# A change to a kernel

A Trainium2 kernel in raw Bass. Each change is traced through the code before it is run; then its result is given, and at the end why.

## The inputs

From the reference program:

~~~python
kernel_name = 'mk_flamingo_gated_d1_seqx_r8_055a3b'
~~~

The reference program's inputs, by name, type and shape:

~~~text
x: float32 [4, 256, 256]
ctx_2048: float32 [4, 256, 256]
g_xattn: float32 [1]
g_ffn: float32 [1]
L0_xattn_ln_w: float32 [256]
L0_xattn_ln_b: float32 [256]
L0_xattn_wq: float32 [2048, 256]
L0_xattn_wq_scale: float32 []
L0_xattn_q_in_scale: float32 [256]
L0_xattn_wqx: float32 [2048, 256]
L0_xattn_wqx_scale: float32 []
L0_xattn_qx_in_scale: float32 [256]
L0_xattn_wk: float32 [1024, 256]
L0_xattn_wk_scale: float32 []
L0_xattn_k_in_scale: float32 [256]
L0_xattn_wv: float32 [1024, 256]
L0_xattn_wv_scale: float32 []
L0_xattn_v_in_scale: float32 [256]
L0_xattn_w_kv_x: float32 [2048, 256]
L0_xattn_qln_w: float32 [128]
L0_xattn_qln_b: float32 [128]
L0_xattn_kln_w: float32 [128]
L0_xattn_kln_b: float32 [128]
L0_xattn_qxln_w: float32 [128]
L0_xattn_qxln_b: float32 [128]
L0_xattn_kxln_w: float32 [128]
L0_xattn_kxln_b: float32 [128]
L0_xattn_wproj: float32 [256, 4096]
L0_xattn_proj_w_scale: float32 []
L0_xattn_proj_in_scale: float32 []
L0_xattn_proj_smooth: float32 [4096]
L0_ffn_w_gate: float32 [256, 8]
L0_ffn_w1: float32 [8, 256, 512]
L0_ffn_w3: float32 [8, 256, 512]
L0_ffn_w2: float32 [8, 512, 256]
~~~

## The kernel

This version passes the check below. Parts that the changes do not touch are left out, as marked.

~~~python
from contextlib import ExitStack
import concourse.bass as bass
from concourse import mybir
P = 128
F32, F32R = mybir.dt.float32, mybir.dt.float32r
BF16, F16, I16 = mybir.dt.bfloat16, mybir.dt.float16, mybir.dt.int16
ALU = mybir.AluOpType
ACT = mybir.ActivationFunctionType
AX = mybir.AxisListType.X
EPS = 1e-5
FP8_MAX = 448.0
GRID = 2.0 ** -8
CLIP = FP8_MAX * GRID
ROUND7 = 1.5 * 2.0 ** 23 * 2.0 ** 7
WHOLE = 1.5 * 2.0 ** 23
C_LNW, C_LNB, C_INS, C_HLN, C_SMOOTH, C_SCAL = 0, 2, 4, 12, 20, 52
N_COLS = 60
S_WQ, S_WQX, S_WK, S_WV, S_PROJ, S_PIN, S_GX, S_GF = range(8)
def attention(nc, x, ctxT, wT, wkvT, wpT, cols, eye, acc, attn_gate, ident, col, half, spare, row_norm):
    B, S, H = x.shape
    T = B * S
    NT = T // P
    KT = H // P
    ST = S // P
    D = P
    G = 8
    BLK = 8 * D
    NC_C = 6
    HC = 2 * S
    es = ExitStack()
    with es:
        def sb(name, shape, dt=F32):
            return es.enter_context(nc.sbuf_tensor(name, shape, dt))
        def sem(name):
            return es.enter_context(nc.semaphore(name))
        def bank(name):
            return es.enter_context(nc.psum_tensor(name, [P, 512], F32))
        inv_in = sb("inv_in", [P, 8])
        inv_smooth = sb("inv_smooth", [P, 32])
# ... lines 40 to 53 stand in the diff
        w_raw = spare[:].rearrange("p (k c) -> p k c", k=KT)
        x1 = spare[:].rearrange("p (t h) -> p t h", t=NT)
        x1_stat6 = sb("x1_stat6", [P, NT, 6])
        x1_mv = sb("x1_mv", [P, NT, 2])
        x1_rstd = sb("x1_rstd", [P, NT])
        w_sum = sb("w_sum", [P, KT, NC_C])
        w_scale = sb("w_scale", [P, KT, 8])
        w_mean = sb("w_mean", [P, KT, NC_C])
        w_ring = sb("w_ring", [P, 2, 2, KT, BLK], F32R)
# ... lines 63 to 72 stand in the diff
        v_lo = sb("v_lo", [P, B, ST, 2 * D], F32R)
# ... lines 74 to 80 stand in the diff
        y16 = sb("y16", [P, 2, 2 * S], F16)
        cq = sb("cq", [P, 2, 2, 2 * S], F32R)
        gate = sb("gate", [P, 4])
        pj_a, pj_b = bank("pj_a"), bank("pj_b")
# ... lines 85 to 95 stand in the diff
        wp_hi_done, wp_ready = sem("wp_hi_done"), sem("wp_ready")
        pj_done, stats_ready, var_eps, rstd_ready, normq_done, normkv_done = (
            sem("pj_done"), sem("stats_ready"), sem("var_eps"), sem("rstd_ready"),
            sem("normq_done"), sem("normkv_done"))
        tq_done, aff_done, qhi_done, khi_done, ksplit_done, qsplit_done, xsplit_done = (
            sem("tq_done"), sem("aff_done"), sem("qhi_done"), sem("khi_done"), sem("ksplit_done"),
            sem("qsplit_done"), sem("xsplit_done"))
        scores_done, max_done, exp_done, rsum_ready, probs_ready = (
            sem("scores_done"), sem("max_done"), sem("exp_done"), sem("rsum_ready"), sem("probs_ready"))
# ... lines 105 to 120 stand in the diff
            return not isinstance(unit, int) or unit < U
        def later(g, par, b, by):
            n = b + by
            return (g + n // B, (par + n // B) % 2, n % B)
        block = es.enter_context(nc.Block())
        def steps(eng, step):
            for g in range(G):
                for b in range(B):
                    step(g, g % 2, b)
        @block.sync
        def _(sp):
# ... lines 132 to 134 left out
            def load_w(g):
                for blk, src, at, n in ((0, wq_v, g * 2 * D, 2), (2, wq_v, g * 2 * D + 2 * G * D, 2),
                                        (4, wq_v, g * D + 4 * G * D, 1), (7, wq_v, g * D + 5 * G * D, 1),
                                        (5, wkv_v, g * D, 1), (6, wkv_v, g * D + G * D, 1)):
                    sp.dma_start(w_raw[:, :, blk * D:(blk + n) * D],
                                 src[:, :, bass.ds(at, n * D)]).then_inc(w_loaded, 16)
            def load_wp(g):
# ... lines 142 to 152 stand in the diff
                sp.sem_inc(sync_gate, 1)
                load_w(g)
                sp.wait_ge(wp_ready, g)
                sp.sem_inc(sync_gate, 1)
                load_wp(g)
            sp.wait_ge(w_ready, G)
            sp.dma_start(x1, x.rearrange("b (s p) h -> p (b s) h", p=P)).then_inc(x_reloaded, 16)
        @block.tensor
        def _(pe):
            def project_q(v, par, b, st, to=pj_a, free=None):
                n = 2 * v + st if free is None else free
                t0 = (b * ST + st) * P
                if above(n, 0):
                    pe.wait_ge(normq_done, n)
                for typ, c0 in ((0, 0), (1, 2 * D)):
                    for i, (k, part) in enumerate(((0, 0), (0, 1), (1, 0), (1, 1))):
                        m = pe.matmul(to[:, c0:c0 + 2 * D], xq[:, typ, k, t0:t0 + P],
                                      w_ring[:, par, part, k, c0:c0 + 2 * D], start=i == 0, stop=i == 3)
                m.then_inc(pj_done, 1)
            def project_kv(v, par, b, st, to=pj_b, free=None):
                n = 2 * v + st if free is None else free
                t0 = (b * ST + st) * P
                if above(n, 0):
                    pe.wait_ge(normkv_done, n)
                for typ, c0, o0 in ((2, 4 * D, 0), (3, 7 * D, 3 * D)):
                    for i, (k, part) in enumerate(((0, 0), (0, 1), (1, 0), (1, 1))):
                        pe.matmul(to[:, o0:o0 + D], xq[:, typ, k, t0:t0 + P],
                                  w_ring[:, par, part, k, c0:c0 + D], start=i == 0, stop=i == 3)
                trio = [(k, c, part) for k in range(KT) for c, part in ((ctx_hi, 0), (ctx_hi, 1), (ctx_lo, 0))]
                for i, (k, c, part) in enumerate(trio):
                    m = pe.matmul(to[:, D:3 * D], c[:, k, t0:t0 + P], w_ring[:, par, part, k, 5 * D:7 * D],
                                  start=i == 0, stop=i == len(trio) - 1)
                m.then_inc(pj_done, 1)
# ... lines 186 to 201 left out
            def turn_probs(u, a, st):
                f = 4 * u + 2 * a + st
                pe.wait_ge(probs_ready, f + 1)
                if above(f, 0):
                    pe.wait_ge(ptlo_done, f)
                for kt in range(ST):
                    for h in range(2):
# ... lines 209 to 223 stand in the diff
                if above(2 * u + a, 0):
                    pe.wait_ge(o_read, 2 * u + a)
                vc = (1 - a) * D
                trio = [(kt, l, r) for kt in range(ST) for l, r in ((v_hi, pt_hi), (v_lo, pt_hi), (v_hi, pt_lo))]
                for i, (kt, l, r) in enumerate(trio):
                    m = pe.matmul(o_bank[:], l[:, b, kt, vc:vc + D],
# ... lines 230 to 232 left out
            def out_project(g, par, b, u, st):
                if st == 0:
# ... lines 235 to 237 left out
                    if above(u, 0):
                        pe.wait_ge(acc_read, u)
                n = 0
                for a in range(2):
                    for h in range(2):
                        for part in range(2):
                            m = pe.matmul(acc_bank[:, st * H:(st + 1) * H],
                                          cq[:, b % 2, a, h * S + st * P:h * S + (st + 1) * P],
                                          wp_ring[:, par, part, 2 * a + h, :], start=n == 0, stop=n == 7)
# ... lines 247 to 272 stand in the diff
                bh = later(g, par, b, 1)[2]
                g1, p1, b1 = later(g, par, b, -1)
                g2, p2, b2 = later(g, par, b, -2)
                if above(u, 0):
                    turn_probs(u - 1, 1, 0)
                scores(u, b, 0, 0)
# ... lines 279 to 284 stand in the diff
                    project_q(u + 2, pv, bv, 0)
                if above(u, 0):
                    turn_probs(u - 1, 1, 1)
                if below(u + 2):
                    project_kv(u + 2, pv, bv, 0)
                if above(u, 1):
# ... lines 291 to 315 left out
        def _(act):
            def square_q(v, st, src=pj_a):
                act.wait_ge(pj_done, 2 * (2 * v + st) + 1)
# ... lines 319 to 321 left out
            def square_kv(v, b, st, src=pj_b):
                act.wait_ge(pj_done, 2 * (2 * v + st) + 2)
# ... lines 324 to 326 left out
                if st == 0 and above(v, B - 1):
                    act.wait_ge(pv_done, 2 * v - 2 * B + 2)
                act.copy(v_hi[:, b, st, :], src[:, 2 * D:4 * D]).then_inc(stats_ready, 1)
            def exps(u, a, st):
                f = 4 * u + 2 * a + st
                act.wait_ge(max_done, f + 1)
                if above(f, 1):
                    act.wait_ge(pt_done, f - 1)
                for h in range(2):
                    e = act.activation(probs[:, st, h * S:(h + 1) * S], s_bank[st][:, h * S:(h + 1) * S], ACT.Exp,
                                       bias=nmax[:, st, h:h + 1], accum_out=psumm[:, st, h:h + 1])
                e.then_inc(exp_done, 1)
            def probs_hi(u, a, st):
# ... lines 340 to 350 stand in the diff
                n = 2 * u + a
                act.wait_ge(pv_done, n + 1)
                if not isinstance(n, int):
                    act.sem_inc(act_gate, 1)
                if above(n, 1):
                    act.wait_ge(clip_done, n - 1)
                    if not isinstance(n, int):
                        act.sem_inc(act_gate, 1)
                for h in range(2):
                    m = act.activation(y_bf[:, a, h * S:(h + 1) * S], o_bank[:, h * S:(h + 1) * S], ACT.Copy,
# ... lines 361 to 388 stand in the diff
                    act.wait_ge(stats_ready, n)
                if n >= 2:
# ... lines 391 to 409 stand in the diff
                    c = 2 * b + place if g > 0 else (b - 1) * 9 + 2 * place
                    for n in ((c,) if g > 0 else (c, c + 1)):
                        if 0 <= n < 4:
                            weights_hi(g + 1, (g + 1) % 2, n)
            def step(g, par, b):
                u = 4 * g + b
                bv = (b + 2) % B
# ... lines 417 to 448 left out
        def _(dve):
            def head_bc(r, n):
                return r.rearrange("p (n o) -> p n o", o=1).broadcast_to([P, n, D])
            def normalise_q(v, b, st, src=pj_a):
                dve.wait_ge(rstd_ready, 2 * v + st + 1)
                dve.tensor_tensor(qn[:, b % 2, st, 0:4 * D].rearrange("p (n d) -> p n d", d=D),
                                  src[:].rearrange("p (n d) -> p n d", d=D), head_bc(rstd[:, st, 0:4], 4),
                                  ALU.mult).then_inc(normq_done, 1)
            def normalise_kv(v, b, st, src=pj_b):
                dve.wait_ge(rstd_ready, 2 * v + st + 1)
                dve.tensor_tensor(qn[:, b % 2, st, 4 * D:6 * D].rearrange("p (n d) -> p n d", d=D),
                                  src[:, 0:2 * D].rearrange("p (n d) -> p n d", d=D),
                                  head_bc(rstd[:, st, 4:6], 2), ALU.mult)
                dve.tensor_tensor(v_lo[:, b, st, :], src[:, 2 * D:4 * D], v_hi[:, b, st, :].bitcast(F32),
                                  ALU.subtract).then_inc(normkv_done, 1)
            def split_heads(u, b, i):
                c = slice(*((0, HC), (2 * HC, 3 * HC), (HC, 2 * HC))[i])
                if i == 1:
                    dve.wait_ge(aff_done, 3 * u + 2)
                    dve.tensor_copy(qk_hi[:, b % 2, c], qk[:, c]).then_inc(khi_done, 1)
                    dve.wait_ge(khi_done, u + 1)
                else:
                    dve.wait_ge(qhi_done, 2 * u + 1 + i // 2)
                dve.tensor_tensor(qk_lo[:, b % 2, c], qk[:, c], qk_hi[:, b % 2, c].bitcast(F32),
                                  ALU.subtract).then_inc((qsplit_done, ksplit_done, xsplit_done)[i], 1)
# ... lines 474 to 477 left out
            def row_sum(u, a, st):
                dve.wait_ge(exp_done, 4 * u + 2 * a + st + 1)
                dve.reciprocal(rsum[:, st, :], psumm[:, st, :]).then_inc(rsum_ready, 1)
            def probs_lo(u, a, st):
                dve.wait_ge(pthi_done, 4 * u + 2 * a + st + 1)
                c = slice(st * P, (st + 1) * P)
                dve.tensor_tensor(pt_lo[:, :, c], pt_bank[:].rearrange("p (n s) -> p n s", n=4),
                                  pt_hi[:, :, c].bitcast(F32), ALU.subtract).then_inc(ptlo_done, 1)
            def quantise(u, a):
                n = 2 * u + a
                if above(n, 1):
                    dve.wait_ge(cq_done, n - 1)
                dve.wait_ge(o_read, n + 1)
                dve.tensor_scalar(y16[:, a, :], y_bf[:, a, :], -CLIP, CLIP, ALU.max, ALU.min).then_inc(clip_done, 1)
                dve.wait_ge(clip_done, n + 1)
                dve.tensor_scalar(y16[:, a, :].bitcast(I16), y16[:, a, :].bitcast(I16), ROUND7, -ROUND7,
                                  ALU.add, ALU.add).then_inc(grid_done, 1)
# ... lines 495 to 501 stand in the diff
                dve.wait_ge(gated, 3)
                dve.wait_ge(acc_read, U - B + b + 1)
                for t in tiles:
                    dve.scalar_tensor_tensor(x1[:, t, :], acc[:, t, :], attn_gate[:, 0:1], x1[:, t, :],
                                             ALU.mult, ALU.add).then_inc(x1_ready, 1)
                for t in tiles:
                    dve.wait_ge(x1_ready, t + 1)
                    dve.bn_stats(x1_stat6[:, t, :], x1[:, t, :]).then_inc(x1_stats, 1)
                for t in tiles:
                    dve.wait_ge(x1_stats, t + 1)
                    dve.bn_aggr(x1_mv[:, t, :], x1_stat6[:, t, :]).then_inc(x1_mean, 1)
            def x1_normalise(b):
                dve.wait_ge(x1_rstd_ready, b + 1)
                for t in range(b * ST, (b + 1) * ST):
                    dve.tensor_scalar(acc[:, t, :], x1[:, t, :], x1_mv[:, t, 0:1], x1_rstd[:, t:t + 1],
                                      ALU.subtract, ALU.mult).then_inc(row_norm, 1)
            def sum_weights(g, k):
# ... lines 519 to 532 stand in the diff
                    m.then_inc(w_centred, 1)
            def weights_lo(g, par, c):
                dve.wait_ge(w_hi_done, 4 * g + c + 1)
                k, c0 = c // 2, (c % 2) * BLK // 2
                m = dve.tensor_tensor(w_ring[:, par, 1, k, c0:c0 + BLK // 2], w_raw[:, k, c0:c0 + BLK // 2],
# ... lines 538 to 617 stand in the diff
                if b == 2 and g + 2 < G and place > 0:
                    sum_weights(g + 2, place)
                if b == 3 and g + 2 < G:
                    centre_weights(g + 2, 0, ((0, 1, 2, 3), (4, 5, 7))[place])
                if b == 0 and g > 0 and g + 1 < G:
                    centre_weights(g + 1, 1, ((0, 1, 2, 3), (4, 5, 7))[place])
# ... lines 624 to 693 left out
        def _(pool):
# ... lines 695 to 698 left out
            def power(v, st):
                n = 2 * v + st
                wait(stats_ready, n + 1)
                pool.tensor_scalar(rstd[:, st, 0:6], ssq[:, st, 0:6], EPS, 1.0, ALU.add, ALU.mult).then_inc(var_eps, 1)
                wait(var_eps, n + 1)
                pool.tensor_tensor(rstd[:, st, 0:6], rstd[:, st, 0:6], half[:, 0:6], ALU.pow).then_inc(rstd_ready, 1)
# ... lines 705 to 711 left out
            def heads_hi(u, b, i):
                wait(aff_done, 3 * u + i + 1)
                c = slice(i // 2 * HC, (i // 2 + 1) * HC)
                pool.tensor_scalar(qk_hi[:, b % 2, c], qk[:, c], 1.0, 1.0, ALU.mult, ALU.mult).then_inc(qhi_done, 1)
            def widen(u, b, a):
                wait(grid_done, 2 * u + a + 1)
                if above(u, 1):
                    wait(out_done, u - 1)
                pool.tensor_scalar(cq[:, b % 2, a, :], y16[:, a, :], 1.0 / GRID, 1.0, ALU.mult, ALU.mult)\
                    .then_inc(cq_done, 1)
            def x1_power(b):
                pool.wait_ge(x1_mean, (b + 1) * ST)
                r = x1_rstd[:, b * ST:(b + 1) * ST]
                pool.tensor_scalar(r, x1_mv[:, b * ST:(b + 1) * ST, 1], EPS, 1.0, ALU.add, ALU.mult).then_inc(x1_eps, 1)
                pool.wait_ge(x1_eps, b + 1)
                pool.tensor_tensor(r, r, half[:, 0:ST], ALU.pow).then_inc(x1_rstd_ready, 1)
            def wp_hi(g, par, a):
                if a == 0:
                    wait(wp_loaded, 32 * (g + 1))
                    if above(g, 1):
                        wait(out_done, 4 * (g - 1))
                n = slice(2 * a, 2 * a + 2)
                pool.tensor_scalar(wp_ring[:, par, 0, n], wp_raw[:, n], 1.0, 1.0, ALU.mult, ALU.mult).then_inc(wp_hi_done, 1)
            def wp_lo(g, par, a):
                wait(wp_hi_done, 2 * g + a + 1)
                n = slice(2 * a, 2 * a + 2)
                m = pool.tensor_tensor(wp_ring[:, par, 1, n], wp_raw[:, n], wp_ring[:, par, 0, n].bitcast(F32),
# ... lines 739 to 772 stand in the diff
                b1, bh = (b - 1) % B, (b + 1) % B
                prep = below(4 * g + 4)
                if above(u, 0):
# ... lines 776 to 781 stand in the diff
                if isinstance(u, int) and u == U - 1:
                    x1_power(0)
                if below(u + 1):
                    heads_hi(u + 1, bh, 0)
# ... lines 786 to 789 left out
                if above(u, 0):
                    widen(u - 1, b1, 1)
# ... lines 792 to 797 stand in the diff
            steps(pool, step)
            scale_probs(U - 1, 1, 1)
            widen(U - 1, B - 1, 0)
            x1_power(B - 3)
            x1_power(B - 2)
            widen(U - 1, B - 1, 1)
            x1_power(B - 1)
def experts(nc, w_gate, w1, w3, w2, tables, out, acc, attn_gate, ident, col, half, spare, row_norm, x_hat, row_sum, SLOTS):
    NT, H = acc.shape[1:]
    E, _, I = w1.shape
    KT, IT = H // P, I // P
    TOP = 2
    CAP = 30.0
    es = ExitStack()
    with es:
        def sb(name, shape, dt=F32):
            return es.enter_context(nc.sbuf_tensor(name, shape, dt))
        def sem(name):
            return es.enter_context(nc.semaphore(name))
# ... lines 817 to 835 left out
        before = sb("before", [P, P], BF16)
# ... lines 837 to 898 left out
        def _(sp):
# ... lines 900 to 921 left out
        def _(pe):
# ... lines 923 to 957 left out
            for i in range(KT * NT // 4):
                k, t0 = i % KT, 4 * (i // KT)
# ... lines 960 to 1014 left out
        def _(act):
# ... lines 1016 to 1018 left out
            for i in range(KT * NT // 4):
                k, t0 = i % KT, 4 * (i // KT)
# ... lines 1021 to 1023 left out
            act.activation(cap[:], y_bank[0][:, 0:NT * E].rearrange("p (t e) -> p t e", e=E), ACT.Tanh,
                           scale=1.0 / CAP).then_inc(capped, 1)
# ... lines 1026 to 1047 left out
        def _(dve):
# ... lines 1049 to 1142 left out
        def _(pool):
# ... lines 1144 to 1167 left out
def block_kernel(nc, x, ctxT, wT, wkvT, wpT, cols, eye, w_gate, w1, w3, w2, tables, out):
    B, S, H = x.shape
    slots = slot_count(B * S, w1.shape[0])
    x_hat = nc.dram_tensor("x_hat", [B * S + P, H], F32).ap()
    row_sum = nc.dram_tensor("row_sum", [B * S + P, H], F32).ap()
    with (
        nc.sbuf_tensor("acc", [P, B * S // P, H], F32) as acc,
        nc.sbuf_tensor("attn_gate", [P, 1], F32) as attn_gate,
        nc.sbuf_tensor("ident", [P, P], F32) as ident,
        nc.sbuf_tensor("col", [P, N_COLS], F32) as col,
        nc.sbuf_tensor("half", [P, 8], F32) as half,
        nc.sbuf_tensor("spare", [P, B * S // P * H], F32) as spare,
# ... lines 1180 to 1183 left out
def table_columns(experts, slots, rows):
    at, firsts = 0, []
# ... lines 1186 to 1232 left out
~~~

## The check

Each version is built for the chip and then run in the instruction-level simulator with its race detector on. The run must end, and the outputs must be finite and agree with the reference within bounds. A version can fail by a data race, a semaphore race, a deadlock, NaN or inf, wrong values, a read of memory that it has not written, or a refusal by the build. The simulator fills memory that was never written with NaN and refuses most reads of bytes that still belong to an earlier tile.

## Change 1, to the kernel above

~~~diff
--- before.py
+++ after.py
@@ -40,14 +40,11 @@
         head_w = sb("head_w", [P, 8])
         stat6 = sb("stat6", [P, NT, 6])
         mv = sb("mv", [P, NT, 2])
-        lnr = sb("lnr", [P, 5, NT])
+        lnr = sb("lnr", [P, NT])
+        in_scale = sb("in_scale", [P, 8])
+        in_shift = sb("in_shift", [P, 8])
         QN = 2 * ST * NC_C * D
-        TH = T // 2
-        start = sb("start", [P, QN // 2 + KT * TH + 3 * TH // 2 + NC_C * D // 2])
-        ctx_raw = start[:, 0:KT * T].rearrange("p (k t) -> p k t", k=KT)
-        lnT = [start[:, i * QN // 2:i * QN // 2 + KT * TH].rearrange("p (k t) -> p k t", k=KT) for i in range(2)]
-        ybf_in, *y16_in = [start[:, QN // 2 + KT * TH + i * TH // 2:QN // 2 + KT * TH + (i + 1) * TH // 2]
-                           .bitcast((BF16, F16, F16)[i]) for i in range(3)]
+        start = sb("start", [P, QN + NC_C * D // 2])
         xq = sb("xq", [P, 4, KT, T], F32R)
         ctx_hi = sb("ctx_hi", [P, KT, T], F32R)
         ctx_lo = sb("ctx_lo", [P, KT, T], F32R)
@@ -63,10 +60,12 @@
         wp_raw = sb("wp_raw", [P, 4, H])
         wp_ring = sb("wp_ring", [P, 2, 2, 4, H], F32R)
         qn = start[:, 0:QN].rearrange("p (u s c) -> p u s c", u=2, s=ST)
-        sq_junk = start[:, QN // 2 + KT * TH + 3 * TH // 2:].bitcast(BF16).rearrange("p (n d) -> p n d", d=D)
+        sq_junk = start[:, QN:].bitcast(BF16).rearrange("p (n d) -> p n d", d=D)
         ssq = sb("ssq", [P, ST, 8])
         rstd = sb("rstd", [P, ST, 8])
-        qk = sb("qk", [P, 3 * HC])
+        shared = sb("shared", [P, 2 * 2 * S + 3 * HC])
+        qk = shared[:, 2 * 2 * S:]
+        ctx_raw = shared[:, 0:KT * T].rearrange("p (k t) -> p k t", k=KT)
         qk_hi = sb("qk_hi", [P, 2, 3 * HC], F32R)
         qk_lo = sb("qk_lo", [P, 2, 3 * HC], F32R)
         v_hi = sb("v_hi", [P, B, ST, 2 * D], F32R)
@@ -74,7 +73,7 @@
         nmax = sb("nmax", [P, 2, 2])
         psumm = sb("psumm", [P, 2, 2])
         rsum = sb("rsum", [P, 2, 2])
-        probs = sb("probs", [P, 2, 2 * S])
+        probs = shared[:, 0:2 * 2 * S].rearrange("p (s t) -> p s t", s=2)
         pt_hi = sb("pt_hi", [P, ST * 2, S], F32R)
         pt_lo = sb("pt_lo", [P, ST * 2, S], F32R)
         y_bf = sb("y_bf", [P, 2, 2 * S], BF16)
@@ -85,11 +84,14 @@
         s_bank = [bank("s_0"), bank("s_1")]
         t_bank = [bank("t_0"), bank("t_1")]
         o_bank, acc_bank = bank("o_bank"), bank("acc_bank")
-        cols_loaded, x_loaded, ctx_loaded = sem("cols_loaded"), sem("x_loaded"), sem("ctx_loaded")
+        cols_loaded = sem("cols_loaded")
+        x_loaded = [sem(f"x_loaded_{c}") for c in range(3)]
+        ctx_loaded = [sem(f"ctx_loaded_{c}") for c in range(3)]
         w_loaded, wp_loaded = sem("w_loaded"), sem("wp_loaded")
         consts_ready, ln_stats, ln_chain, ln_rstd = sem("consts_ready"), sem("ln_stats"), sem("ln_chain"), sem("ln_rstd")
-        z_ready, zt_done, ln_ready = sem("z_ready"), sem("zt_done"), sem("ln_ready")
+        z_ready, zt_done = sem("z_ready"), sem("zt_done")
         xq_y, xq_clip, xq_grid, xq_ready = sem("xq_y"), sem("xq_clip"), sem("xq_grid"), sem("xq_ready")
+        first_centred = sem("first_centred")
         ctx_hi_done, ctx_split = sem("ctx_hi_done"), sem("ctx_split")
         w_summed, w_centred = sem("w_summed"), sem("w_centred")
         w_hi_done, w_ready = sem("w_hi_done"), sem("w_ready")
@@ -105,16 +107,29 @@
         pt_done, pthi_done, ptlo_done = sem("pt_done"), sem("pthi_done"), sem("ptlo_done")
         pv_done, o_read, clip_done, grid_done, cq_done = (
             sem("pv_done"), sem("o_read"), sem("clip_done"), sem("grid_done"), sem("cq_done"))
-        out_done, acc_read, acc_zero = sem("out_done"), sem("acc_read"), sem("acc_zero")
+        out_done, acc_read = sem("out_done"), sem("acc_read")
         gated, x_reloaded, x1_ready = sem("gated"), sem("x_reloaded"), sem("x1_ready")
         x1_stats, x1_mean, x1_eps, x1_rstd_ready = sem("x1_stats"), sem("x1_mean"), sem("x1_eps"), sem("x1_rstd_ready")
         act_gate, w_meaned, w_scales_ready = sem("act_gate"), sem("w_meaned"), sem("w_scales_ready")
-        ones_set = sem("ones_set")
+        ones_set, inverted = sem("ones_set"), sem("inverted")
         pool_gate, sync_gate, var_eps0 = sem("pool_gate"), sem("sync_gate"), sem("var_eps0")
         W_DMAS = 6
         U = B * G
         pt_bank, hd_bank = t_bank
         early_banks = ((pj_a, pj_b), s_bank, (o_bank, acc_bank), (pj_a, pj_b))
+        chunks = ((0, 2), (2, 4), (4, 8))
+        y_bf_all = y_bf[:].rearrange("p a s -> p (a s)")
+        y16_all = y16[:].rearrange("p a s -> p (a s)")
+        def input_tile(n):
+            c = min(n // 8, 2)
+            i, w, slots = n - 8 * c, (chunks[c][1] - chunks[c][0]) * P, 4 if c < 2 else 2
+            typ, k, slot = i // KT, i % KT, i % slots
+            src = t_bank[c][:, k * w:(k + 1) * w] if c < 2 else t_bank[k][:]
+            slot = slice(slot * w, (slot + 1) * w)
+            to = xq[:, typ, k, chunks[c][0] * P:chunks[c][1] * P]
+            return c, typ * KT + k, src, y_bf_all[:, slot], y16_all[:, slot], to
+        def slot_users(n):
+            return n - 3 if n < 16 else (14, 16)[n - 16] if n < 18 else n - 1
         def above(value, least):
             return not isinstance(value, int) or value > least
         def below(unit):
@@ -142,11 +157,21 @@
                 for a in range(2):
                     sp.dma_start(wp_raw[:, 2 * a:2 * a + 2, :],
                                  wp_v[:, bass.ds(g * 2 + a * 2 * G, 2), :]).then_inc(wp_loaded, 16)
-            sp.dma_start(acc[:], x.rearrange("b (s p) h -> p (b s) h", p=P)).then_inc(x_loaded, 16)
+            def load_x(c):
+                t = slice(*chunks[c])
+                sp.dma_start(acc[:, t], x.rearrange("b (s p) h -> p (b s) h", p=P)[:, t]).then_inc(x_loaded[c], 16)
+            def load_ctx(c):
+                t = slice(chunks[c][0] * P, chunks[c][1] * P)
+                sp.dma_start(ctx_raw[:, :, t], ctxT.rearrange("(k p) t -> p k t", p=P)[:, :, t]).then_inc(ctx_loaded[c], 16)
+            load_x(0)
             sp.dma_start(col[:], cols).then_inc(cols_loaded, 16)
             sp.dma_start(ident[:], eye).then_inc(cols_loaded, 16)
-            sp.dma_start(ctx_raw, ctxT.rearrange("(k p) t -> p k t", p=P)).then_inc(ctx_loaded, 16)
+            load_x(1)
             load_w(0)
+            load_ctx(0)
+            load_ctx(1)
+            load_x(2)
+            load_ctx(2)
             load_wp(0)
             with sp.Fori(1, G) as g:
                 sp.wait_ge(w_ready, g)
@@ -209,15 +234,15 @@
                         c = (kt * 2 + h) * P
                         m = pe.transpose(pt_bank[:, c:c + P], probs[:, st, h * S + kt * P:h * S + (kt + 1) * P], ident[:])
                 m.then_inc(pt_done, 1)
-            def turn_heads(u, b, i):
+            def turn_heads(u, b, i, to=hd_bank):
                 if i < 2:
                     pe.wait_ge((normq_done, normkv_done)[i], 2 * u + 2)
-                if above(3 * u + i, 0):
+                if u > 0:
                     pe.wait_ge(aff_done, 3 * u + i)
                 for j, blk in enumerate(((0, 1), (4, 5), (2, 3))[i]):
                     for st in range(ST):
                         c = (j * ST + st) * P
-                        m = pe.transpose(hd_bank[:, c:c + P], qn[:, b % 2, st, blk * D:(blk + 1) * D], ident[:])
+                        m = pe.transpose(to[:, c:c + P], qn[:, b % 2, st, blk * D:(blk + 1) * D], ident[:])
                 m.then_inc(tq_done, 1)
             def values(u, b, a):
                 pe.wait_ge(ptlo_done, 4 * u + 2 * a + 2)
@@ -247,26 +272,36 @@
                             n += 1
                 if st == ST - 1:
                     m.then_inc(out_done, 1)
+            def turn_input(c):
+                pe.wait_ge(z_ready, c + 1)
+                if c == 2:
+                    pe.wait_ge(xq_y, 16)
+                for k in range(KT):
+                    for j, t in enumerate(range(*chunks[c])):
+                        to = t_bank[c][:, (k * 2 + j) * P:(k * 2 + j + 1) * P] if c < 2 else t_bank[k][:, j * P:(j + 1) * P]
+                        m = pe.transpose(to, acc[:, t, k * P:(k + 1) * P], ident[:])
+                m.then_inc(zt_done, 1)
             pe.wait_ge(cols_loaded, 32)
-            for i in range(KT * NT // 4):
-                k, t0 = i % KT, 4 * (i // KT)
-                pe.wait_ge(z_ready, t0 + 4)
-                if i >= 2:
-                    pe.wait_ge(ln_ready, i - 1)
-                for j in range(4):
-                    m = pe.transpose(t_bank[i % 2][:, j * P:(j + 1) * P], acc[:, t0 + j, k * P:(k + 1) * P], ident[:])
-                m.then_inc(zt_done, 1)
-            pe.wait_ge(xq_ready, 4 * KT)
-            pe.wait_ge(ctx_split, 1)
+            turn_input(0)
+            turn_input(1)
+            pe.wait_ge(xq_ready, 8)
             pe.wait_ge(w_ready, 1)
-            for n in range(3):
-                project_q(n // ST, 0, n // ST, n % ST, *early_banks[n][:1], 0)
-                project_kv(n // ST, 0, n // ST, n % ST, *early_banks[n][1:], 0)
+            for n in range(2):
+                project_q(0, 0, 0, n, early_banks[n][0], 0)
+                if n == 0:
+                    pe.wait_ge(ctx_split, 1)
+                project_kv(0, 0, 0, n, early_banks[n][1], 0)
+            turn_input(2)
+            pe.wait_ge(xq_ready, 16)
+            pe.wait_ge(ctx_split, 2)
+            project_q(1, 0, 1, 0, o_bank, 0)
+            project_kv(1, 0, 1, 0, acc_bank, 0)
             project_q(1, 0, 1, 1, pj_a, 1)
             project_kv(1, 0, 1, 1, pj_b, 1)
-            for i in range(3):
-                turn_heads(0, 0, i)
-            pe.wait_ge(xq_ready, 8 * KT)
+            turn_heads(0, 0, 0, s_bank[0])
+            turn_heads(0, 0, 1, s_bank[1])
+            pe.wait_ge(xq_y, 24)
+            turn_heads(0, 0, 2)
             def step(g, par, b):
                 u = 4 * g + b
                 gv, pv, bv = later(g, par, b, 2)
@@ -279,6 +314,9 @@
                 scores(u, b, 0, 1)
                 if below(u + 1):
                     turn_heads(u + 1, bh, 0)
+                if u == 0:
+                    pe.wait_ge(xq_ready, 24)
+                    pe.wait_ge(ctx_split, 3)
                 if below(u + 2):
                     if bv == 0:
                         pe.wait_ge(w_ready, gv + 1)
@@ -340,11 +378,11 @@
                 act.wait_ge(pt_done, 4 * u + 2 * a + st + 1)
                 act.copy(pt_hi[:, :, st * P:(st + 1) * P],
                          pt_bank[:].rearrange("p (n s) -> p n s", n=4)).then_inc(pthi_done, 1)
-            def affine(u, i):
+            def affine(u, i, src=hd_bank):
                 act.wait_ge(tq_done, 3 * u + i + 1)
                 at = (0, 2 * HC, HC)[i]
                 for w, c0, n in (((0, 0, HC),), ((2, 0, S), (3, S, S)), ((1, 0, HC),))[i]:
-                    m = act.activation(qk[:, at + c0:at + c0 + n], hd_bank[:, c0:c0 + n], ACT.Identity,
+                    m = act.activation(qk[:, at + c0:at + c0 + n], src[:, c0:c0 + n], ACT.Identity,
                                        scale=head_w[:, 2 * w:2 * w + 1], bias=head_w[:, 2 * w + 1:2 * w + 2])
                 m.then_inc(aff_done, 1)
             def smooth(g, u, a):
@@ -361,28 +399,27 @@
                                        scale=inv_smooth[:, bass.ds(g * 2 + a * 16 + h, 1)])
                 m.then_inc(o_read, 1)
             def weights_hi(g, par, c):
-                act.wait_ge(w_centred, 2 * g + 1 + c // 2)
-                if c == 0:
-                    if above(g, 1):
-                        act.wait_ge(pj_done, 16 * (g - 1))
+                if g == 0:
+                    act.wait_ge((w_centred, first_centred)[c // 2], 1)
+                else:
+                    act.wait_ge(w_centred, 2 * g + c // 2)
+                if c == 0 and g > 1:
+                    act.wait_ge(pj_done, 16 * (g - 1))
                 k, c0 = c // 2, (c % 2) * BLK // 2
                 act.copy(w_ring[:, par, 0, k, c0:c0 + BLK // 2], w_raw[:, k, c0:c0 + BLK // 2]).then_inc(w_hi_done, 1)
             act.wait_ge(cols_loaded, 32)
             act.activation(gate[:, 0:1], col[:, C_SCAL + S_GX:C_SCAL + S_GX + 1], ACT.Tanh).then_inc(gated, 1)
-            act.wait_ge(ctx_loaded, 16)
-            act.copy(ctx_hi[:], ctx_raw).then_inc(ctx_hi_done, 1)
-            act.wait_ge(ctx_split, 1)
-            for i in range(KT * NT // 4):
-                half_i, k = i // KT, i % KT
-                act.wait_ge(zt_done, i + 1)
-                act.activation(lnT[half_i][:, k, :], t_bank[i % 2][:], ACT.Identity,
-                               scale=col[:, C_LNW + k:C_LNW + k + 1],
-                               bias=col[:, C_LNB + k:C_LNB + k + 1]).then_inc(ln_ready, 1)
-            def widen_in(n):
-                half_i, typ, k = n // (4 * KT), n // KT % 4, n % KT
-                act.wait_ge(xq_grid, n + 1)
-                act.activation(xq[:, typ, k, half_i * TH:(half_i + 1) * TH], y16_in[n % 2], ACT.Copy,
-                               scale=1.0 / GRID).then_inc(xq_ready, 1)
+            def affine_in(n):
+                c, col_i, src, to, _, _ = input_tile(n)
+                act.wait_ge(zt_done, c + 1)
+                if n >= 4:
+                    act.wait_ge(xq_clip, slot_users(n))
+                act.activation(to, src, ACT.Identity, scale=in_scale[:, col_i:col_i + 1],
+                               bias=in_shift[:, col_i:col_i + 1]).then_inc(xq_y, 1)
+            def split_ctx(c):
+                act.wait_ge(ctx_loaded[c], 16)
+                t = slice(chunks[c][0] * P, chunks[c][1] * P)
+                act.copy(ctx_hi[:, :, t], ctx_raw[:, :, t]).then_inc(ctx_hi_done, 1)
             def square(n):
                 v, st = n // ST, n % ST
                 if n >= 1:
@@ -391,19 +428,32 @@
                     act.wait_ge(rstd_ready, n - 1)
                 square_q(v, st, early_banks[n][0])
                 square_kv(v, v, st, early_banks[n][1])
-            for n in range(4 * KT):
-                widen_in(n)
-                if n in (4, 6):
-                    weights_hi(0, 0, n - 4)
-                    weights_hi(0, 0, n - 3)
             act.wait_ge(consts_ready, 1)
-            for n in range(4 * KT, 8 * KT):
-                widen_in(n)
-                if n in (4 * KT + 3, 4 * KT + 6):
-                    square(n % (4 * KT) // 3 - 1)
+            for n in range(8):
+                affine_in(n)
+            split_ctx(0)
+            for n in range(8, 12):
+                affine_in(n)
+            weights_hi(0, 0, 0)
+            weights_hi(0, 0, 1)
+            for n in range(12, 16):
+                affine_in(n)
+            weights_hi(0, 0, 2)
+            weights_hi(0, 0, 3)
+            split_ctx(1)
+            square(0)
+            split_ctx(2)
+            square(1)
+            for n in range(16, 20):
+                affine_in(n)
+            act.wait_ge(ctx_split, 2)
+            affine(0, 0, s_bank[0])
+            affine(0, 1, s_bank[1])
+            for n in range(20, 24):
+                affine_in(n)
             square(2)
-            for i in range(3):
-                affine(0, i)
+            act.wait_ge(ctx_split, 3)
+            affine(0, 2)
             square(3)
             def prepare(g, b, place):
                 if g + 1 < G and b < 2:
@@ -495,7 +545,10 @@
             def accumulate(u, b):
                 dve.wait_ge(out_done, u + 1)
                 a = acc[:, b * ST:(b + 1) * ST, :].rearrange("p s h -> p (s h)")
-                dve.tensor_tensor(a, acc_bank[:], a, ALU.add).then_inc(acc_read, 1)
+                if u < B:
+                    dve.tensor_copy(a, acc_bank[:]).then_inc(acc_read, 1)
+                else:
+                    dve.tensor_tensor(a, acc_bank[:], a, ALU.add).then_inc(acc_read, 1)
             def x1_tiles(b):
                 tiles = range(b * ST, (b + 1) * ST)
                 dve.wait_ge(x_reloaded, 16)
@@ -519,14 +572,14 @@
                 dve.wait_ge(w_loaded, 16 * W_DMAS * (g + 1))
                 dve.tensor_reduce(w_sum[:, k], w_raw[:, k, 0:NC_C * D].rearrange("p (n d) -> p n d", d=D), AX,
                                   ALU.add).then_inc(w_summed, 1)
-                dve.wait_ge(w_summed, KT * g + k + 1)
-                dve.tensor_scalar(w_mean[:, k], w_sum[:, k], 1.0 / D, None, ALU.mult).then_inc(w_meaned, 1)
+                dve.wait_ge(w_summed, KT * g + (1 - k if g == 0 else k) + 1)
+                dve.tensor_scalar(w_mean[:, k], w_sum[:, k], -1.0 / D, None, ALU.mult).then_inc(w_meaned, 1)
             def centre_weights(g, k, blocks):
-                dve.wait_ge(w_meaned, KT * g + k + 1)
+                dve.wait_ge(w_meaned, KT * g + (1 - k if g == 0 else k) + 1)
                 for n in blocks:
                     w = w_raw[:, k, n * D:(n + 1) * D]
                     if n < NC_C:
-                        m = dve.tensor_scalar(w, w, w_mean[:, k, n:n + 1], w_scale[:, k, n:n + 1], ALU.subtract, ALU.mult)
+                        m = dve.tensor_scalar(w, w, w_mean[:, k, n:n + 1], w_scale[:, k, n:n + 1], ALU.add, ALU.mult)
                     else:
                         m = dve.tensor_scalar(w, w, w_scale[:, k, n:n + 1], None, ALU.mult)
                 if n == 7:
@@ -538,80 +591,104 @@
                                       w_ring[:, par, 0, k, c0:c0 + BLK // 2].bitcast(F32), ALU.subtract)
                 if c == 3:
                     m.then_inc(w_ready, 1)
-            dve.memset(half[:], -0.5)
+            def row_stats(c):
+                tiles = range(*chunks[c])
+                dve.wait_ge(x_loaded[c], 16)
+                for t in tiles:
+                    dve.bn_stats(stat6[:, t, :], acc[:, t, :]).then_inc(ln_chain, 1)
+                dve.wait_ge(ln_chain, tiles[-1] + 1)
+                for t in tiles:
+                    m = dve.bn_aggr(mv[:, t, :], stat6[:, t, :])
+                m.then_inc(ln_stats, 1)
+            def row_normalise(c):
+                dve.wait_ge(ln_rstd, c + 1)
+                for t in range(*chunks[c]):
+                    m = dve.tensor_scalar(acc[:, t, :], acc[:, t, :], mv[:, t, 0:1], lnr[:, t:t + 1], ALU.subtract, ALU.mult)
+                m.then_inc(z_ready, 1)
+            def clip_in(n):
+                _, _, _, y, to, _ = input_tile(n)
+                dve.wait_ge(xq_y, n + 1)
+                if n >= 4:
+                    dve.wait_ge(xq_ready, slot_users(n))
+                dve.tensor_scalar(to, y, -CLIP, CLIP, ALU.max, ALU.min).then_inc(xq_clip, 1)
+            def round_in(n):
+                to = input_tile(n)[4].bitcast(I16)
+                dve.wait_ge(xq_clip, n + 1)
+                dve.tensor_scalar(to, to, ROUND7, -ROUND7, ALU.add, ALU.add).then_inc(xq_grid, 1)
+            def quantise_in(first, last):
+                for n in range(first, last):
+                    clip_in(n)
+                    if n > first:
+                        round_in(n - 1)
+                round_in(last - 1)
+            def ctx_rest(c):
+                dve.wait_ge(ctx_hi_done, c + 1)
+                t = slice(chunks[c][0] * P, chunks[c][1] * P)
+                dve.tensor_tensor(ctx_lo[:, :, t], ctx_raw[:, :, t], ctx_hi[:, :, t].bitcast(F32),
+                                  ALU.subtract).then_inc(ctx_split, 1)
+            dve.memset(half[:], -0.5).then_inc(ones_set, 1)
             dve.memset(w_scale[:], 1.0).then_inc(ones_set, 1)
-            dve.wait_ge(x_loaded, 16)
-            for t in range(NT):
-                dve.bn_stats(stat6[:, t, :], acc[:, t, :]).then_inc(ln_chain, 1)
-            dve.wait_ge(ln_chain, NT)
-            for t in range(NT):
-                m = dve.bn_aggr(mv[:, t, :], stat6[:, t, :])
-            m.then_inc(ln_stats, 1)
+            row_stats(0)
             dve.wait_ge(cols_loaded, 32)
-            dve.reciprocal(inv_in[:], col[:, C_INS:C_INS + 8])
-            dve.reciprocal(inv_smooth[:], col[:, C_SMOOTH:C_SMOOTH + 32]).then_inc(ln_chain, 1)
+            dve.reciprocal(inv_in[:], col[:, C_INS:C_INS + 8]).then_inc(inverted, 1)
+            dve.reciprocal(inv_smooth[:], col[:, C_SMOOTH:C_SMOOTH + 32]).then_inc(inverted, 1)
             for i in range(4):
-                m = dve.tensor_scalar(head_w[:, 2 * i:2 * i + 2], col[:, C_HLN + 2 * i:C_HLN + 2 * i + 2],
-                                      float(D) ** -0.5 if i < 2 else 1.0, None, ALU.mult)
-            dve.wait_ge(ln_chain, NT + 1)
-            dve.tensor_scalar(inv_in[:], inv_in[:], GRID, None, ALU.mult)
-            dve.tensor_scalar(inv_smooth[:], inv_smooth[:], GRID, None, ALU.mult).then_inc(consts_ready, 1)
-            dve.wait_ge(ones_set, 1)
+                dve.tensor_scalar(head_w[:, 2 * i:2 * i + 2], col[:, C_HLN + 2 * i:C_HLN + 2 * i + 2],
+                                  float(D) ** -0.5 if i < 2 else 1.0, None, ALU.mult)
+            dve.wait_ge(inverted, 2)
+            dve.tensor_scalar(inv_smooth[:], inv_smooth[:], GRID, None, ALU.mult)
+            for i in range(4):
+                v = inv_in[:, i * KT:(i + 1) * KT]
+                dve.scalar_tensor_tensor(in_scale[:, i * KT:(i + 1) * KT], v, GRID, col[:, C_LNW:C_LNW + KT], ALU.mult, ALU.mult)
+                m = dve.scalar_tensor_tensor(in_shift[:, i * KT:(i + 1) * KT], v, GRID, col[:, C_LNB:C_LNB + KT],
+                                             ALU.mult, ALU.mult)
+            m.then_inc(consts_ready, 1)
+            row_normalise(0)
+            dve.wait_ge(ones_set, 2)
             for i, blks in enumerate(((0, 1), (2, 3), (4,), (7,))):
                 for n in blks:
                     m = dve.tensor_tensor(w_scale[:, :, n], col[:, C_INS + i * KT:C_INS + (i + 1) * KT],
                                           col[:, C_SCAL + i:C_SCAL + i + 1].broadcast_to([P, KT]), ALU.mult)
             m.then_inc(w_scales_ready, 1)
-            dve.wait_ge(ctx_hi_done, 1)
-            dve.tensor_tensor(ctx_lo[:], ctx_raw, ctx_hi[:].bitcast(F32), ALU.subtract).then_inc(ctx_split, 1)
-            dve.wait_ge(ln_rstd, 1)
-            for t in range(NT):
-                dve.tensor_scalar(acc[:, t, :], acc[:, t, :], mv[:, t, 0:1], lnr[:, 4, t:t + 1],
-                                  ALU.subtract, ALU.mult).then_inc(z_ready, 1)
+            row_stats(1)
+            quantise_in(0, 3)
+            row_normalise(1)
+            quantise_in(3, 5)
             dve.wait_ge(w_scales_ready, 1)
-            for k in range(KT):
-                sum_weights(0, k)
-                centre_weights(0, k, (0, 1, 2, 3, 4, 5, 7))
-            dve.wait_ge(consts_ready, 1)
-            def scaled_in(n):
-                half_i, typ_k = n // (4 * KT), n % (4 * KT)
-                dve.wait_ge(ln_ready, half_i * KT + n % KT + 1)
-                dve.tensor_scalar(ybf_in, lnT[half_i][:, n % KT, :], inv_in[:, typ_k:typ_k + 1], CLIP,
-                                  ALU.mult, ALU.min).then_inc(xq_y, 1)
-            def quantise_in(first, last):
-                scaled_in(first)
-                for n in range(first, last):
-                    dve.wait_ge(xq_y, n + 1)
-                    if n >= 2:
-                        dve.wait_ge(xq_ready, n - 1)
-                    dve.tensor_scalar(y16_in[n % 2], ybf_in, -CLIP, None, ALU.max).then_inc(xq_clip, 1)
-                    dve.wait_ge(xq_clip, n + 1)
-                    if n + 1 < last:
-                        scaled_in(n + 1)
-                    dve.tensor_scalar(y16_in[n % 2].bitcast(I16), y16_in[n % 2].bitcast(I16), ROUND7, -ROUND7,
-                                      ALU.add, ALU.add).then_inc(xq_grid, 1)
-            quantise_in(0, 4 * KT)
-            for c in range(4):
-                weights_lo(0, 0, c)
-            quantise_in(4 * KT, 8 * KT)
+            sum_weights(0, 1)
+            sum_weights(0, 0)
+            quantise_in(5, 8)
+            centre_weights(0, 0, (0, 1, 2, 3, 4, 5, 7))
+            ctx_rest(0)
+            quantise_in(8, 10)
+            weights_lo(0, 0, 0)
+            weights_lo(0, 0, 1)
+            row_stats(2)
+            quantise_in(10, 13)
+            weights_lo(0, 0, 2)
+            weights_lo(0, 0, 3)
+            row_normalise(2)
+            quantise_in(13, 16)
+            ctx_rest(1)
             normalise_q(0, 0, 0, early_banks[0][0])
             normalise_kv(0, 0, 0, early_banks[0][1])
-            dve.wait_ge(zt_done, KT * NT // 4)
-            dve.memset(acc[:], 0.0).then_inc(acc_zero, 1)
-            dve.wait_ge(acc_zero, 1)
+            ctx_rest(2)
+            normalise_q(0, 0, 1, early_banks[1][0])
+            normalise_kv(0, 0, 1, early_banks[1][1])
+            quantise_in(16, 20)
+            split_heads(0, 0, 0)
+            split_heads(0, 0, 1)
+            quantise_in(20, 24)
+            normalise_q(1, 1, 0, early_banks[2][0])
+            normalise_kv(1, 1, 0, early_banks[2][1])
+            split_heads(0, 0, 2)
+            normalise_q(1, 1, 1, early_banks[3][0])
+            normalise_kv(1, 1, 1, early_banks[3][1])
             dve.wait_ge(gated, 1)
             dve.tensor_tensor(gate[:, 1:2], col[:, C_SCAL + S_PROJ:C_SCAL + S_PROJ + 1],
                               col[:, C_SCAL + S_PIN:C_SCAL + S_PIN + 1], ALU.mult).then_inc(gated, 1)
             dve.wait_ge(gated, 2)
             dve.tensor_tensor(attn_gate[:], gate[:, 0:1], gate[:, 1:2], ALU.mult).then_inc(gated, 1)
-            normalise_q(0, 0, 1, early_banks[1][0])
-            normalise_kv(0, 0, 1, early_banks[1][1])
-            for i in range(3):
-                split_heads(0, 0, i)
-            dve.wait_ge(xq_ready, 8 * KT)
-            for n in (2, 3):
-                normalise_q(1, 1, n - 2, early_banks[n][0])
-                normalise_kv(1, 1, n - 2, early_banks[n][1])
             def prepare(g, b, place):
                 if g == 0 and b == 0:
                     centre_weights(1, place, (0, 1, 2, 3, 4, 5, 7))
@@ -739,34 +816,44 @@
                                        ALU.subtract)
                 if a == 1:
                     m.then_inc(wp_ready, 1)
-            r1, sq, var2, r2, rr = (lnr[:, i, :] for i in range(5))
-            v = mv[:, :, 1]
-            pool.wait_ge(ln_stats, 1)
-            pool.tensor_scalar(r1, v, EPS, 1.0, ALU.add, ALU.mult).then_inc(var_eps0, 1)
-            pool.wait_ge(var_eps0, 1)
-            pool.tensor_tensor(r1, r1, half[:], ALU.pow).then_inc(var_eps0, 1)
-            pool.wait_ge(var_eps0, 2)
-            pool.tensor_tensor(sq, r1, r1, ALU.mult).then_inc(var_eps0, 1)
-            pool.wait_ge(var_eps0, 3)
-            pool.tensor_tensor(var2, sq, v, ALU.mult).then_inc(var_eps0, 1)
-            pool.wait_ge(var_eps0, 4)
-            pool.tensor_scalar(var2, var2, EPS, 1.0, ALU.add, ALU.mult).then_inc(var_eps0, 1)
-            pool.wait_ge(var_eps0, 5)
-            pool.tensor_tensor(r2, var2, half[:], ALU.pow).then_inc(var_eps0, 1)
-            pool.wait_ge(var_eps0, 6)
-            pool.tensor_tensor(rr, r1, r2, ALU.mult).then_inc(ln_rstd, 1)
-            pool.wait_ge(cols_loaded, 32)
-            for a in range(2):
-                wp_hi(0, 0, a)
-            for a in range(2):
-                wp_lo(0, 0, a)
+            def row_power(c):
+                t = slice(*chunks[c])
+                pool.wait_ge(ln_stats, c + 1)
+                pool.tensor_scalar(lnr[:, t], mv[:, t, 1], 1.0 + EPS, EPS * EPS, ALU.mult, ALU.add).then_inc(var_eps0, 1)
+                pool.wait_ge(var_eps0, c + 1)
+                pool.tensor_tensor(lnr[:, t], lnr[:, t], half[:, t], ALU.pow).then_inc(ln_rstd, 1)
+            def widen_in(n):
+                y, to = input_tile(n)[4:]
+                pool.wait_ge(xq_grid, n + 1)
+                pool.tensor_scalar(to, y, 1.0 / GRID, 1.0, ALU.mult, ALU.mult).then_inc(xq_ready, 1)
+            pool.wait_ge(ones_set, 1)
+            row_power(0)
+            row_power(1)
+            for n in range(6):
+                widen_in(n)
+            pool.wait_ge(w_meaned, 1)
+            pool.wait_ge(w_scales_ready, 1)
+            for n in (0, 1, 2, 3, 4, 5):
+                w = w_raw[:, 1, n * D:(n + 1) * D]
+                pool.tensor_scalar(w, w, w_mean[:, 1, n:n + 1], w_scale[:, 1, n:n + 1], ALU.add, ALU.mult)
+            pool.tensor_scalar(w_raw[:, 1, 7 * D:8 * D], w_raw[:, 1, 7 * D:8 * D], w_scale[:, 1, 7:8], 1.0, ALU.mult,
+                               ALU.mult).then_inc(first_centred, 1)
+            for n in range(6, 10):
+                widen_in(n)
+            row_power(2)
+            for n in range(10, 16):
+                widen_in(n)
             power(0, 0)
+            pool.wait_ge(normkv_done, 1)
             power(0, 1)
-            pool.wait_ge(normkv_done, 1)
+            widen_in(16)
+            widen_in(17)
+            heads_hi(0, 0, 0)
+            pool.wait_ge(normkv_done, 2)
             power(1, 0)
-            heads_hi(0, 0, 0)
+            for n in range(18, 24):
+                widen_in(n)
             heads_hi(0, 0, 2)
-            pool.wait_ge(normkv_done, 2)
             power(1, 1)
             def step(g, par, b):
                 u = 4 * g + b
@@ -776,6 +863,8 @@
                     scale_probs(u - 1, 1, 1)
                     heads_hi(u, b, 2)
                     widen(u - 1, b1, 0)
+                if u < 2:
+                    wp_hi(0, 0, u)
                 if prep:
                     if b >= 2:
                         wp_hi(g + 1, 1 - par, b - 2)
@@ -792,6 +881,8 @@
                 scale_probs(u, 1, 0)
                 if below(u + 2):
                     power(u + 2, 1)
+                if u < 2:
+                    wp_lo(0, 0, u)
                 if prep:
                     if b >= 2:
                         wp_lo(g + 1, 1 - par, b - 2)
~~~

### Trace

**Step 1. Hunks in order.**
- Buffers: `lnr` becomes [P, 8]; `in_scale` and `in_shift` are new. `start` is 3072+384 words, was 3712. `shared` (2560 words) holds `probs`, `qk` and `ctx_raw`.
- Semaphores: `x_loaded` and `ctx_loaded` become lists of three; `first_centred` and `inverted` are new; `ln_ready` and `acc_zero` go.
- Helpers: `chunks`, `input_tile` and `slot_users` index `y_bf`, `y16`, `xq` and `t_bank`.
- SP: x and context load in three chunks each.
- PE: `turn_heads` takes a bank; `turn_input` is new; projections are reordered; step 0 gains waits.
- ACT: `affine` takes a source; `weights_hi` waits change; `affine_in` and `split_ctx` are new; the start-up order is new.
- DVE: `accumulate` copies for u < 4; means are negated; the start-up order is new.
- Pool: `row_power` and `widen_in` are new; Pool centres weights for k=1; `wp_hi`/`wp_lo` of g=0 move into steps 0 and 1.

**Step 2. Aliasing in `shared`.** With S=256 and T=1024, `ctx_raw` is words 0..2047, `probs` 0..1023 and `qk` 1024..2559. Does `affine(0, 0)` overwrite live context? It writes words 1024..1535, which are k=1 tokens 0..511, chunks 0 and 1. `act.wait_ge(ctx_split, 2)` closes that. `affine(0, 2)` writes words 1536..2047, chunk 2, behind `act.wait_ge(ctx_split, 3)`. The first `exps` writes `probs` later on ACT, behind the same wait.

**Step 3. Row statistics.** `ln_chain` reaches 2, 4, 8, and the waits `tiles[-1] + 1` are 2, 4, 8. `half` is written before `ones_set` 1, which Pool awaits. The old chain gave ((v+e)(v/(v+e)+e))^-0.5, which equals (v(1+e)+e²)^-0.5, the new expression. Values agree.

**Step 4. Weights of g=0.** `sum_weights(0, 1)` runs first, waiting `w_summed` 1, and k=0 waits 2. Pool centres k=1 after `w_meaned` 1 and `w_scales_ready` 1. `w_mean` is now negative and the op is `ALU.add`, so the sign is right. `w_centred` receives 1 in g=0, then 2 and 3 in g=1; `2 * g + c // 2` gives 2 and 3. `first_centred` covers c=2 and 3 of g=0. The operands are SBUF with one-column pointer scalars, so no PSUM rule applies to Pool here.

**Step 5. Banks.** `turn_input(2)` rewrites both `t_bank`s behind `xq_y` 16, after ACT's sixteen reads. `turn_heads(0, 0, 0, s_bank[0])` waits `normq_done` 2, after the normalise that read that bank. i=1 waits `normkv_done` 2, and i=2 waits `xq_y` 24. `turn_heads(1, ...)` waits `aff_done` 3 or more. No two engines are left unordered on these.

**Step 6. `acc` without a memset.** `accumulate` for u=0..3 writes tiles 2b and 2b+1 by `tensor_copy` after `out_done` u+1. PE's transposes of `acc` come earlier in its queue, and the Trainium skill's TensorE page has matmuls complete in program order. The first trips overwrite, so the removed zeroing is replaced.

**Step 7. Slot counts.** For n=4..15 the wait is n-3, tile n-4 finished, same 256-wide slot. n=16 needs tiles 12 and 13: 14. n=17 needs 14 and 15: 16. From n=18 on there are two 512-wide slots, so n-1 means tile n-2 finished: n=20 gives 19, n=22 gives 21. The same counts govern `xq_clip` on ACT and `xq_ready` on DVE. Reuse is safe; whether all queues can advance remains open.

**Step 8. Start-up up to tile 15.** DVE `quantise_in(0, 3)` needs `xq_y` 3, given by ACT. `clip_in(4)` needs `xq_ready` 1, and Pool reaches `widen_in(0)` after `row_power(1)`, whose `ln_stats` 2 is already issued. Pool's wait for `w_meaned` 1 is met before `quantise_in(5, 8)`. `row_power(2)` needs `row_stats(2)`, which precedes `quantise_in(10, 13)`. `clip_in(15)` needs `xq_ready` 12, that is `widen_in(11)`, whose `xq_grid` 12 is already issued. `square(0)` gets its projection from `xq_ready` 8, `w_ready` 1 and `ctx_split` 1. This part moves.

**Step 9. Tiles 16 to 19.** Pool: `power(0, 0)`, wait `normkv_done` 1, `power(0, 1)`, `widen_in(16)`, `widen_in(17)`, `heads_hi(0, 0, 0)`. DVE: `clip_in(18)` waits `xq_ready` 17, and `round_in(16)` is already ahead of it, so `widen_in(16)` delivers. `clip_in(19)` waits 18, after `round_in(17)`, and is met. ACT: `affine_in(19)` waits `xq_clip` 18, met. Then `affine(0, 0)` and `affine(0, 1)` run, `heads_hi(0, 0, 0)` sees `aff_done` 1, and DVE's two `split_heads` finish. At this point `xq_clip` is 20, `xq_ready` 18 and `stats_ready` 2.

**Step 10. Tiles 20 to 23: can each queue go on?**
- Pool's next lines are `pool.wait_ge(normkv_done, 2)` (met) and `power(1, 0)`, with n=2, so `wait(stats_ready, n + 1)` needs 3. Only afterwards comes `for n in range(18, 24): widen_in(n)`.
- `stats_ready` is raised by `act.copy(v_hi...)` in `square_kv`; the waits in `square` and `power` count one per square. Squares 0 and 1 give 2. The third is `square(2)`, which ACT issues after `for n in range(20, 24): affine_in(n)`.
- ACT: `affine_in(20)` needs `xq_clip` 19, met; `affine_in(21)` needs 20, met; `affine_in(22)` needs 21, so tile 20 must be clipped.
- DVE: `clip_in(20)` has `xq_y` 21, but `dve.wait_ge(xq_ready, slot_users(n))` needs 19, so `widen_in(18)` must have run. Pool is still at `power(1, 0)`.

The ring is ACT `affine_in(22)` → DVE `clip_in(20)` → Pool `widen_in(18)`, queued behind `power(1, 0)` → ACT `square(2)`, queued behind `affine_in(22)`.

**Step 11. Can another increment break the ring?** `xq_ready` comes only from `widen_in`, `xq_clip` only from `clip_in`. A few bodies around `square_q` and `square_kv` are left out, but `power` for n=0, 1, 2 requires one `stats_ready` per square if it is to guard `ssq`. PE cannot help: its projection into `o_bank` is already done, and it stops at `pe.wait_ge(xq_y, 24)` with `xq_y` at 22. Engine queues are in order, so no later line overtakes.

**Step 12. Remaining places.** `start` shrinks by 256 words, `probs` and `qk` keep their size inside `shared`, and the additions are small, so space is no concern. `wp_hi(0, 0, u)` and `wp_lo(0, 0, u)` in steps 0 and 1 are never reached.

**Step 13. Weighing.** No race, illegal operand or wrong value turned up in the printed lines ahead of tile 20. The ring of step 10 depends on fixed queue order and counts, so it holds on every schedule. The forecast is a hang in start-up, with ACT, DVE, Pool and PE all waiting.

Verdict before the run: it deadlocks (chance of passing: 3 in 100).

### Result

The version deadlocked.

~~~text
DeadlockException: Deadlock detected!
simulate(): machine quiescent with 27 timeline(s) still parked — deadlock:
  core 0 I-108: parked on SemWait { wait: SyncWait { sync_type: semaphore, id: 128, ant_name: Some("wp_ready"), wait_mode: sem_ge_reg, wait_value: None, wait_reg: Some("SP_SP___fori_68_i_snap_71") }, receive_overhead_ns: 0 }
  core 0 I-254: parked on SemWait { wait: SyncWait { sync_type: semaphore, id: 116, ant_name: Some("xq_y"), wait_mode: sem_ge_imm, wait_value: Some(24), wait_reg: None }, receive_overhead_ns: 29 }
  core 0 I-5193: parked on SemWait { wait: SyncWait { sync_type: semaphore, id: 117, ant_name: Some("xq_clip"), wait_mode: sem_ge_imm, wait_value: Some(21), wait_reg: None }, receive_overhead_ns: 8 }
  core 0 I-7295: parked on SemWait { wait: SyncWait { sync_type: semaphore, id: 119, ant_name: Some("xq_ready"), wait_mode: sem_ge_imm, wait_value: Some(19), wait_reg: None }, receive_overhead_ns: 7 }
  core 0 I-9400: parked on SemWait { wait: SyncWait { sync_type: semaphore, id: 130, ant_name: Some("stats_ready"), wait_mode: sem_ge_imm, wait_value: Some(3), wait_reg: None }, receive_overhead_ns: 35 }
[cut]
~~~

## Trying a fix

Step 10 of the trace found this ring. DVE's `clip_in(20)` is parked at `xq_ready` 19, ACT's `affine_in(22)` at `xq_clip` 21, Pool's `power(1, 0)` at `stats_ready` 3 and PE at `xq_y` 24. Pool must issue `widen_in(18)` and its successors without first waiting for `square(2)`.

~~~diff
--- before.py
+++ after.py
@@ -851,7 +851,7 @@
             heads_hi(0, 0, 0)
             pool.wait_ge(normkv_done, 2)
-            power(1, 0)
             for n in range(18, 24):
                 widen_in(n)
+            power(1, 0)
             heads_hi(0, 0, 2)
             power(1, 1)
~~~

Pool now widens tiles 18 to 23 using only `xq_grid`, so `xq_ready`, `xq_clip` and `xq_y` reach 24 and ACT arrives at `square(2)`. `power(1, 0)` then gives `rstd_ready` 3, still before `heads_hi(0, 0, 2)` and `power(1, 1)`, and the wait for `normkv_done` 2 still protects `rstd`. No count or buffer changes. The remaining risk is a fault in the main steps, hidden by the hang, such as the late `wp_hi` and `wp_lo` calls or left-out waits. Chance of passing: 86 in 100.

The patched version passed the check.

The pass confirms that the `power(1, 0)` position closed the ring and that the forecast's remaining risk did not show; the patched version was not run on a chip. It cures the fault and keeps the change. "`widen_in(18)` and its successors" asks too much: `affine_in(23)` needs `xq_clip` 22 and `clip_in(21)` needs `xq_ready` 20, so `square(2)` needs only tiles 18 and 19 widened. Tiles 20 to 23 may stand on either side of `power(1, 0)`. The try lists PE with the ring, but PE is only held up by it: the projection that `square(2)` reads is already done, and nothing in the ring waits for what PE issues after `xq_y` 24.

## Why change 1 failed

The deciding rule comes from the code and the message: each queue holds later work behind an unmet wait, so a producer must not stand behind a wait that its own output has to release. In the earlier kernel ACT itself did the widening, in the same queue as the squares, and no Pool `power` stood before it. The change moved the widening to Pool and put tiles 18 to 23 behind `power(1, 0)`, while ACT issues `square(2)` only after `affine_in(23)`. The move alone does not close the ring: the patched version keeps the widening on Pool.

A chip would be harmed too: the Trainium skill's page "Debugging Trainium Hangs" names unsatisfiable semaphore waits as a cause of hangs. That is not run.

The trace in hindsight. Step 10 decided it, and the run of the patched version bears it out. Steps 9 to 11 also hold in their counts at the stop. Step 11 rested partly on the left-out bodies of `square_q` and `square_kv`; Pool's parked wait on `stats_ready` settles that doubt. The message adds SP on `wp_ready`, which fits step 12, since `wp_lo` is never reached in the failing version. The trace named no second fault, and the run showed none.

To carry over. When a slot-reusing pipeline stage moves to another engine's queue, list the waits placed ahead of each trip there and follow each to the engine that must signal it. Check that the signal does not itself need, directly or through other queues, a trip that stands behind the wait.
